# A change to a kernel

A Trainium2 kernel in raw Bass. Each change is traced through the code before it is run; then its result is given, and at the end why.

## The inputs

From the reference program:

~~~python
kernel_name = 'mk_conv_seq_d4_conv_nchw192_85d34d'
~~~

The reference program's inputs, by name, type and shape:

~~~text
x: float32 [4, 192, 56, 56]
L0_conv_bn_gamma: float32 [192]
L0_conv_bn_beta: float32 [192]
L0_conv_qkv_w: float32 [576, 192]
L0_conv_qkv_b: float32 [576]
L0_conv_dm_w: float32 [49, 64, 7, 7]
L0_conv_dm_b: float32 [49]
L0_conv_rel_bias: float32 [49, 6]
L0_conv_proj_w: float32 [192, 192]
L0_conv_proj_b: float32 [192]
L0_conv_c1_w: float32 [768, 192]
L0_conv_c1_b: float32 [768]
L0_conv_c2_w: float32 [192, 768]
L0_conv_c2_b: float32 [192]
L1_conv_wg1: float32 [32, 192]
L1_conv_bn2_g: float32 [32]
L1_conv_bn2_b: float32 [32]
L1_conv_bn2_m: float32 [32]
L1_conv_bn2_v: float32 [32]
L1_conv_wg2: float32 [32, 32]
L1_conv_bg2: float32 [32]
L1_conv_beta: float32 [1]
L1_conv_w1d: float32 [192, 192, 3]
L1_conv_b1d: float32 [192]
L1_conv_bn1_g: float32 [192]
L1_conv_bn1_b: float32 [192]
L1_conv_bn1_m: float32 [192]
L1_conv_bn1_v: float32 [192]
L2_conv_n1g: float32 [192]
L2_conv_n1b: float32 [192]
L2_conv_qkv_w: float32 [576, 192]
L2_conv_qkv_b: float32 [576]
L2_conv_temp: float32 [6, 1, 1]
L2_conv_rpb: float32 [225, 6]
L2_conv_proj_w: float32 [192, 192]
L2_conv_proj_b: float32 [192]
L2_conv_hft_w: float32 [192, 1, 3, 3]
L2_conv_hft_b: float32 [192]
L2_conv_n2g: float32 [192]
L2_conv_n2b: float32 [192]
L2_conv_fc1_w: float32 [768, 192]
L2_conv_fc1_b: float32 [768]
L2_conv_sgn_g: float32 [384]
L2_conv_sgn_b: float32 [384]
L2_conv_sg_w: float32 [384, 1, 3, 3]
L2_conv_sg_b: float32 [384]
L2_conv_fc2_w: float32 [192, 384]
L2_conv_fc2_b: float32 [192]
L3_conv_ln_w: float32 [192]
L3_conv_ln_b: float32 [192]
L3_conv_in_proj_w: float32 [384, 192]
L3_conv_conv_w: float32 [192, 1, 3, 3]
L3_conv_conv_b: float32 [192]
L3_conv_x_proj_w: float32 [4, 20, 192]
L3_conv_dt_proj_w: float32 [4, 192, 12]
L3_conv_dt_proj_b: float32 [4, 192]
L3_conv_A_log: float32 [4, 192, 4]
L3_conv_Ds: float32 [4, 192]
L3_conv_out_norm_w: float32 [192]
L3_conv_out_norm_b: float32 [192]
L3_conv_out_proj_w: float32 [192, 192]
~~~

## The kernel

This version passes the check below. Parts that the changes do not touch are left out, as marked.

~~~python
from contextlib import ExitStack
import numpy as np
import concourse.bass as bass
from concourse import mybir
ACT = mybir.ActivationFunctionType
ALU = mybir.AluOpType
AX = mybir.AxisListType
F32 = mybir.dt.float32
F32R = mybir.dt.float32r
BF16 = mybir.dt.bfloat16
NI, C, HW, W = 4, 192, 3136, 56
EPS = 1e-5
# ... lines 13 to 18 left out
class Prog:
# ... lines 20 to 38 left out
    def ve(self, fn, *waits):
        return self.op("vector", fn, *waits)
    def ac(self, fn, *waits):
        return self.op("scalar", fn, *waits)
    def po(self, fn, *waits):
# ... lines 44 to 147 left out
def at(t, p0, np_, off, *dims):
    if isinstance(t, Bank):
        return Spot(t, p0, np_, off, dims)
    if isinstance(t, tuple):
        t, off = t[0], t[1] + off
    width = 1
    for n in t.shape[1:]:
        width *= n
    return bass.AP(t, p0 * width + off, [[width, np_]] + [list(d) for d in dims])
# ... lines 157 to 177 left out
def tt(out, a, b, op):
    return Act(lambda e: e.tensor_tensor(real(out), real(a), real(b), op), 68 + 1.04 * size(out), pool=100 + 2.2 * size(out))
# ... lines 180 to 202 left out
class Ring:
    def __init__(self, psum, first):
        self.psum, self.first, self.holder = psum, first, [None] * len(first)
    def take(self):
        return Bank(self)
# ... lines 208 to 230 left out
        self.bank, self.p0, self.n, self.off, self.ap = bank, p0, n, off, [(0, n)] + [tuple(x) for x in dims]
# ... lines 232 to 245 left out
    t1 = p.dma(p.sem("n_ld1"), Z[:, :, :], d["c_z"])
    t2 = p.dma(p.sem("n_ld2"), ROW[:, :], d["c_row"], eng="gpsimd")
# ... lines 248 to 267 left out
class Norm:
# ... lines 269 to 287 left out
    def spread(self, kind, waits):
        p = self.p
        bank = self.spreads.take()
# ... lines 291 to 294 left out
    def parts(self, src, copy, *waits):
        (H, R), p = self.rows, self.p
        t1 = copy(H[:, :], src, *waits)
        return t1, p.ve(stt(R[:, :], src, self.k["Z"][:, 3, 0:1], H[:, :].bitcast(F32), ALU.mult, ALU.subtract), t1, self.rows_read)
    def __call__(self, tiles, centre, scale, ready, free=()):
        p = self.p
        p.strand = self.name
        mean = self.stats.take()
        t = self.sums(mean, tiles, range(len(tiles)), (*ready, mean, *self.k["in"]))
        t1, t2 = self.parts(mean[:, 0:224], lambda o, i, *w: p.ac(act(o, i, ACT.Copy), *w), t, self.parted)
        mean.give(t1, t2)
        variance = self.stats.take()
# ... lines 307 to 337 left out
def gated(p, X, gate, waits):
    p.strand, done = "gated", {}
    for j in range(7):
        for m in range(3):
            x = at(X, 0, 128, HW * m + 448 * j, (1, 448))
            done[j] = p.po(ts(x, x, gate[:, m:m + 1], 0.0, ALU.mult, ALU.add), *waits[j])
    return done
def first_norm(p, norms, k, X, x_ready, XN, xn_free, chunks):
    done = {}
    def norm(j):
        xn = lambda m: at(XN, 0, 128, m * HW + 448 * j, (1, 448))
        def centre(m, bank, t):
            return p.ve(tt(xn(m), at(X, 0, 128, m * HW + 448 * j, (1, 448)), bank[:, 0:448], ALU.subtract), t), xn(m)
# ... lines 351 to 356 left out
class Weights:
# ... lines 358 to 361 left out
    def make(self, w, *waits):
# ... lines 363 to 365 left out
        p.ve(tt(L[:, 0, :], w[:, 0, :], H[:, 0, :].bitcast(F32), ALU.subtract), t)
        for img in range(2):
            half = slice(64 * img, 64 * img + 64)
            self.ready = p.ve(tt(L[half, 1, :], w[half, 1 + img, :], H[half, 1, :].bitcast(F32), ALU.subtract))
        return self.ready
    def products(self, out, cols, img, x):
        (H, L, S), half = x, slice(64 * img, 64 * img + 64)
# ... lines 373 to 375 left out
class Parts:
# ... lines 377 to 380 left out
    def make(self, src, *waits, high=None, low=None):
        p = self.p
        high, low = high or p.ac, low or p.po
        k = self.n % len(self.slots)
        self.n += 1
        H, L, S = self.slots[k]
# ... lines 387 to 394 left out
        for img in range(2):
            t2 = low(tt(L[:, img, :], src(img), H[:, img, :].bitcast(F32), ALU.subtract), t, *read)
        for img in range(2):
            t3 = p.ve(tt(S[64 - 64 * img:128 - 64 * img, img, :], half(x, img), S[64 * img:64 * img + 64, img, :].bitcast(F32), ALU.subtract), t)
        return k, self.slots[k], (t, t2, t3)
MIX = ["0", "1", "2", "3", "4", "5", "6", "02", "46", "12", "35", "34", "56", "012", "3456"]
def layer0_qkv(p, ctx, outer, cm, d, PS, q_dram, v_dram):
# ... lines 402 to 437 left out
    for i in range(2):
        zero = p.po(ms(at(QS[i], 0, 128, 0, (29, 96), (28, 2)), 0.0))
# ... lines 440 to 446 left out
    bank = ring.take()
    t_av = p.pe([mm(bank[:, 0:2], swap[:, :], der[:, 4:6])], t_ag, swap_in, bank)
    t1 = p.ve(cp(der[:, 2:4], bank[:, 0:2]), t_av)
    bank.give(t1)
    t2 = p.ve(tt(der[:, 6:7], der[:, 4:5], der[:, 2:3], ALU.subtract), t1)
# ... lines 452 to 463 left out
    bank = ring.take()
# ... lines 465 to 472 left out
    t1 = p.ve(stt(der[:, 12:15], par[:, 4:7], par[:, 10:11], bank[:, 0:3], ALU.mult, ALU.add), t_b)
# ... lines 474 to 478 left out
    def parts(names, rows, wait):
        for name, r in zip(names, rows):
            t = p.ve(cp(DMH[:, MIX.index(name), :], dm(r)), wait)
            t = p.ve(tt(DML[:, MIX.index(name), :], dm(r), DMH[:, MIX.index(name), :].bitcast(F32), ALU.subtract), t)
        return t
    add = lambda o, a, b, *waits: p.po(tt(dm(o), dm(a), dm(b), ALU.add), *waits)
    t = parts(["0", "1", "2", "3", "4", "5", "6"], range(7), dm_in)
    t1 = add(8, 4, 6, add(7, 0, 2, dm_in))
    t1 = add(1, 1, 2, t, t1)
    t1 = add(2, 3, 5, t1)
    t1 = add(5, 5, 6, add(3, 3, 4, t1))
    t = parts(["02", "46", "12", "35", "34", "56"], [7, 8, 1, 2, 3, 5], t1)
    t1 = add(4, 3, 5, add(0, 0, 1, t))
# ... lines 492 to 495 left out
    for n in range(14):
        b, j = divmod(n, 7)
        k = n % 2
        x = lambda m: X[:, b, m * HW + 448 * j:m * HW + 448 * j + 448]
        p.strand = "norm"
        for m in range(3):
            c = 2 * (m == 2)
            tn = p.ve(ts(x(m), x(m), der[:, c:c + 1], der[:, 8 + c // 2:9 + c // 2], ALU.subtract, ALU.mult), x_in[b, m, 1], t_sc)
        kx, parts_x, tx = xs.make(x, tn)
        p.strand = "qk"
        for g in range(3):
            for img in range(2):
                bank = ring.take()
                free = stored_q[k]
                t = p.pe(W.products(bank[:, 0:448], slice(128 * g, 128 * g + 128), img, parts_x), t_w, *tx, bank, free)
                xs.read[kx] += (t,)
                for hd in range(2):
                    for lo in (0, 64):
                        out = at(QS[k], lo, 64, (6 * img + 2 * g + hd) * 232 + (lo == 0), (29, 8), (1, 28))
                        src = at(bank, 64 * hd, 64, int(lo == 0), (56, 8), (2, 28))
                        bias = der[64 * hd:64 * hd + 64, 12 + g:13 + g]
                        if hd:
                            t1 = p.ac(act(out, src, ACT.Identity, bias=bias), t, zero, t_bias, free)
                        else:
                            t2 = p.ve(ts(out, src, bias, None, ALU.add), t, zero, t_bias, free)
                bank.give(t1, t2)
        p.strand = "store"
        for img in range(2):
            stored_q[k] = p.dma(sem_q[k], q_dram[2 * b + img].rearrange("h p n -> p h n")[:, :, 232 * j:232 * j + 232], QS[k][:, img, :, :], t1, t2)
        p.strand = "v"
        for m in range(3):
            bank = ring.take()
            free = stored_v[k]
            if m < 2:
                fns = W.products(bank[:, 0:448], slice(384, 512), m, parts_x)
            else:
                fns = [mm(bank[64 * i:64 * i + 64, 0:448], wq[:, (0, 1 + i)[part], 512:576], x((i, 2)[part]), part == 0, part == 1)
                       for part in range(2) for i in range(2)]
            t = p.pe(fns, tn, *tx, t_w, bank, free)
            t1 = p.ac(act(VS[k][:, m, :], bank[:, 0:448], ACT.Identity, bias=der[:, 15 + (m == 2):16 + (m == 2)]), t, t_bias, free)
            bank.give(t1)
        xs.read[kx] += (t,)
        p.strand = "store"
        for dr, (r, m) in pair_rows(v_dram, b, j):
            stored_v[k] = p.dma(sem_v[k], dr, VS[k][r, m, :], t1)
        stored[b] = (*stored_q, *stored_v)
        if n == 8:
            b_in = [p.dma(sem_b[i], B[:, i, 87:59 * 29], q_dram[i, 0], t_mix, *stored[0]) for i in range(2)]
    p.strand = ""
    return DMH, DML, t_mix, stored, (B, z_b, sem_b, b_in)
def layer0_attention(p, ctx, cm, d, PS, mix, q_dram, v_dram, stored, qk, o_dram):
    nc, ident = p.nc, cm["ident"]
    WH, WL, t_mix = mix
    sb = lambda n, s, dt=F32: ctx.enter_context(nc.sbuf_tensor("la_" + n, s, dt))
    LG = sb("lg", [98, 32, 98])
    SP, TMP = [sb(f"sp{i}", [98, 2, 8, 28]) for i in range(2)], [sb(f"tmp{i}", [98, 392]) for i in range(2)]
    P0, P1, Q1, D1, D3 = (sb(n, [98, 392]) for n in ("p0", "p1", "q1", "d1", "d3"))
    Q0 = sb("q0", [98, 2, 8, 28])
    OS = [sb(f"os{i}", [128, 448]) for i in range(2)]
    ES = [sb(f"es{i}", [98, 8, 49]) for i in range(2)]
    EB = [sb(f"eb{i}", [98, 4 * 266]) for i in range(2)]
    stat = sb("stat", [98, 2, 3, 8])
    par, lb = sb("par", [128, 32]), sb("lb", [98, 18])
    BB, z_b, sem_b, first_in = qk
    B = [BB[:, i, :] for i in range(2)]
    SUM = {n: sb("s" + n, [128, 464]) for n in ("02", "13", "01", "23", "0123")}
    XQ = [[sb(f"x{n}{i}", [128, 16, 31], F32R) for n in "hl"] for i in range(3)]
    VT = sb("vt", [112, 56, 128])
    A = sb("a", [128, 112 * 98])
    VP, VS = lambda n, off, *dims: at(A, 0, n, off, *dims), 7 * 868
    conv_banks, t_banks, x_banks, w_banks = (Ring(PS, r) for r in ((0, 1, 2), (3, 4), (5, 6), (7,)))
    sem_v, sem_o, sem_p = p.sem("la_v"), [p.sem(f"la_o{i}") for i in range(2)], p.sem("la_p")
    units = [(b, h) for b in range(2) for h in range(6)]
    images = [(u, i) for u in range(12) for i in range(2)]
    p.strand = "start"
    par_in = p.dma(sem_p, par[:, :], d["l0_par"])
    t_lb = p.ve(ts(lb[:, 0:6], par[0:98, 13:19], par[0:98, 12:13], None, ALU.add), par_in)
    p.ve(ts(lb[:, 6:12], lb[:, 0:6], 2.0, None, ALU.mult), t_lb)
    t_lb = p.ve(ts(lb[:, 12:18], lb[:, 0:6], -4.0, None, ALU.mult), t_lb)
    z_x = [p.po(ms(at(t, 0, 128, 0, (31, 16), (30, 2)).bitcast(F32), 0.0)) for pair in XQ for t in pair][-1]
    z_e = [p.po(ms(t[:, :], 0.0)) for t in EB][-1]
    b_in, b_read = dict(enumerate(first_in)), [()] * 2
    x_read, sum_read = [z_b, None, None], {n: () for n in SUM}
    mixed = 0
    lg_done, lg_read = {}, None
    sp_read, tmp_read, d_read, q_read = [None] * 2, [None] * 2, [None] * 2, [None] * 2
    e_read = [z_e, z_e]
    a_done, a_read, vp_read, vt_done, vt_read, os_stored = {}, None, {}, {}, None, [None, None]
    def load(n):
        p.strand = "load"
        u, i = images[n]
        b, h = units[u]
        b_in[n] = p.dma(sem_b[n % 2], B[n % 2][:, 87:59 * 29], q_dram[2 * b + i, h], *b_read[n % 2], *stored[b])
    def mix_rows(n):
        nonlocal mixed
        quarter = lambda r: at(BB, 0, 128, 64 * 29 * (n % 2) + 29 * r, (116, 16), (1, 29))
        whole = lambda n: at(SUM[n], 0, 128, 0, (29, 16), (1, 29))
        sums = {"02": (quarter(0), quarter(2)), "13": (quarter(1), quarter(3)), "01": (quarter(0), quarter(1)),
                "23": (quarter(2), quarter(3)), "0123": (whole("01"), whole("23"))}
        made = {}
        for name in ("0", "2", "02", "1", "3", "13", "01", "23", "0123"):
            p.strand = "mix"
            if len(name) == 1:
                src, t = quarter(int(name)), b_in[n]
            else:
                x, y = sums[name]
                src = whole(name)
                t = made[name] = p.po(tt(src, x, y, ALU.add), b_in[n], *sum_read[name], *([made["23"]] if name == "0123" else []))
            k = mixed % 3
            mixed += 1
            hi, lo = (at(q, 0, 128, 1, (31, 16), (1, 29)) for q in XQ[k])
            t1 = p.ac(act(hi, src, ACT.Copy), t, x_read[k], z_x)
            t2 = p.po(tt(lo, src, hi.bitcast(F32), ALU.subtract), t1, x_read[k])
            if len(name) > 1:
                sum_read[name] = (t1, t2)
            if name == "0123":
                sum_read["01"], sum_read["23"] = (*sum_read["01"], t), (*sum_read["23"], t)
            if name == "23":
                b_read[n % 2] = (t1, t2)
            yield XQ[k], (t1, t2), k
    def convolve(n):
        nonlocal d_read, q_read
        u, img = images[n]
        b, h = units[u]
        parts = mix_rows(n)
        bias, bias2, bias4 = (lb[:, 6 * i + h:6 * i + h + 1] for i in range(3))
        def product(rows, in_order):
            q, tx, k = next(parts)
            p.strand = "conv"
            bank = conv_banks.take()
            dims, cols = (((31, 15), (1, 28)), 420) if in_order else (((31, 2), (62, 7), (1, 28)), 392)
            terms = [(w, x, i, row, c) for w, x in ((WH, q[0]), (WL, q[0]), (WH, q[1])) for i, row in enumerate(rows) for c in range(4)]
            fns = [mm(bank[0:98, 0:cols], w[:, MIX.index(row), 98 * c:98 * c + 98], at(x, 0, 128, 31 * i + c, *dims), f == 0, f + 1 == len(terms))
                   for f, (w, x, i, row, c) in enumerate(terms)]
            for f in range(0, len(fns), 12):
                t = p.pe(fns[f:f + 12], *tx, t_mix, bank)
            x_read[k] = t
            return bank, t
        flat = lambda t: t[:, :]
        halves = lambda t: at(t, 0, 98, 0, (196, 2), (1, 196))
        in_bank = lambda t, s: at(t, 0, 98, 28 * s, (28, 2), (56, 7), (1, 28))
        rows_of = lambda t, s: at(t, 0, 98, 224, (-196, 2), (1, 196)) if s else at(t, 0, 98, 0, (224, 2), (1, 196))
        out = lambda r: at(LG, 0, 98, 392 * r + 49 * img, (1568, 2), (98, 4), (1, 49))
        by_pair = lambda t: at(t, 0, 98, 0, (196, 2), (1, 4), (4, 49))
        k = n % 2
        def first(rows, s, b=None):
            bank, t = product(rows, True)
            for e, c in ((0, 8), (1, 7)):
                o, i = at(SP[s], 0, 98, 224 * e, (28, c), (1, 28)), at(bank, 0, 98, 28 * e, (56, c), (1, 28))
                waits = (t, t_lb, sp_read[s])
                t1 = p.ac(act(o, i, ACT.Copy) if b is None else act(o, i, ACT.Identity, bias=b), *waits)
            bank.give(t1)
            return t1
        ta = first(("2", "6"), 0)
        bank, t = product(("0", "4"), False)
        t1 = p.ve(tt(halves(TMP[0]), halves(bank), rows_of(SP[0], 0), ALU.add), t, ta, tmp_read[0])
        tp1 = sp_read[0] = p.ve(stt(halves(P1), halves(bank), bias, rows_of(SP[0], 1), ALU.add, ALU.add), t, ta, t_lb, *d_read)
        bank.give(tp1)
        bank, t = product(("02", "46"), False)
        tp0 = tmp_read[0] = p.ve(stt(flat(P0), bank[0:98, 0:392], bias, flat(TMP[0]), ALU.add, ALU.subtract), t, t1)
        bank.give(tp0)
        ta = first(("1", "5"), 1)
        bank, t = product(("3",), True)
        for e, c in ((0, 8), (1, 7)):
            tq0 = p.ve(tt(Q0[:, e, 0:c, :], at(bank, 0, 98, 28 * e, (56, c), (1, 28)), SP[1][:, e, 0:c, :], ALU.add), t, ta, *q_read)
        t1 = sp_read[1] = p.ve(tt(at(TMP[1], 0, 98, 0, (196, 2), (28, 7), (1, 28)), in_bank(bank, 1), SP[1][:, :, 0:7, :], ALU.add), t, ta, tmp_read[1])
        bank.give(t1)
        bank, t = product(("1", "35"), False)
        tq1 = tmp_read[1] = p.ve(tt(flat(Q1), bank[0:98, 0:392], flat(TMP[1]), ALU.subtract), t, t1, *q_read)
        bank.give(tq1)
        p.strand = "join"
        j1 = p.po(tt(flat(D1), flat(P0), flat(Q1), ALU.add), tp0, tq1, *d_read)
        j3 = p.po(tt(halves(D3), halves(P1), rows_of(Q0, 1), ALU.add), tp1, tq0)
        o0 = p.po(tt(out(0), by_pair(P0), at(Q0, 0, 98, 0, (224, 2), (1, 4), (4, 49)), ALU.add), lg_read)
        o2 = p.po(tt(out(2), by_pair(P1), by_pair(Q1), ALU.add), lg_read)
        ta = first(("12", "56"), 0, bias2)
        p.strand = "join"
        j1 = p.po(tt(halves(D1), halves(D1), rows_of(SP[0], 0), ALU.add), j1, ta)
        j3 = sp_read[0] = p.po(tt(halves(D3), rows_of(SP[0], 1), halves(D3), ALU.subtract), j3, ta)
        bank, t = product(("0", "34"), False)
        t1 = p.ve(stt(flat(TMP[0]), bank[0:98, 0:392], bias4, flat(D1), ALU.add, ALU.add), t, j1, tmp_read[0])
        o3 = p.ve(tt(out(3), by_pair(bank), by_pair(D3), ALU.add), t, j3, lg_read)
        bank.give(o3)
        bank, t = product(("012", "3456"), False)
        o1 = tmp_read[0] = p.ve(tt(out(1), by_pair(bank), by_pair(TMP[0]), ALU.subtract), t, t1, lg_read)
        bank.give(o1)
        d_read, q_read = (o1, o2), (o2,)
        lg_done[n] = (o1, o2)
    def softmax(u, py):
        nonlocal lg_read
        p.strand = f"softmax{py % 2}"
        bank = t_banks.take()
        t = lg_read = p.pe([tr(bank[0:98, 98 * j:98 * j + 98], LG[:, 4 * py + j, :], ident[0:98, 0:98]) for j in range(4)],
                           *lg_done[2 * u], *lg_done[2 * u + 1], bank)
        b = py % 2
        lg, es = at(bank, 0, 98, 0, (49, 8), (1, 49)), at(ES[b], 0, 98, 0, (49, 8), (1, 49))
        top, total, inv = (at(stat, 0, 98, b * 24 + 8 * i, (1, 8)) for i in range(3))
        wide = lambda i, q, n: at(stat, 0, 98, b * 24 + 8 * i + 4 * q, (1, n), (0, 7), (0, 7))
        t1 = p.ve(red(top, lg, ALU.max), t)
        t2 = p.ve(tt(es, lg, at(stat, 0, 98, b * 24, (1, 8), (0, 49)), ALU.subtract), t1)
        bank.give(t2)
        t3 = p.ac(act(es, es, ACT.Exp), t2)
# ... lines 698 to 704 stand in the diff
        p.strand = f"bands{py % 2}"
        for c in range(2 if py >= 2 else 1):
            bank = x_banks.take()
            n = 84 if c else 112
            e_read[q] = t = p.pe([tr(bank[0:n, 98 * j:98 * j + 98], at(EB[q], 0, 98, 266 * j + 14 * (7 + 8 * c - py), (1, n)),
                                     ident[0:98, 0:98]) for j in range(4)], put, bank, a_read, vp_read[u - u % 2])
            dst = at(A, 0, n, ((64 + 8 * (py - 2) if c else 8 * py) + 4 * q) * 98, (1, 392))
            if q == 0:
                t1 = p.ve(cp(dst, bank[0:n, 0:392]), t)
            else:
                t1 = p.ac(act(dst, bank[0:n, 0:392], ACT.Copy), t)
            a_done[q] = t1
            bank.give(t1)
        p.strand = f"softmax{py % 2}"
    def windows(u):
        nonlocal vt_read
        b, h = units[u]
        p.strand = "windows"
        free, done = (a_read, *stored[1]), [None, None]
        for i in range(2):
            v_in = p.dma(sem_v, at(A, 64 * i, 64, VS, (1, HW)), v_dram[2 * b + i][32 * h:32 * h + 64], *free)
        z = None
        for o, dims in ((0, ((868, 7), (1, 42))), (59 * 14, ((868, 7), (1, 42))), (42, ((14, 56), (1, 3))), (6 * 868 + 53, ((14, 56), (1, 3)))):
            z = p.po(ms(VP(128, o, *dims), 0.0), z, *free)
        for n, cols, src, dst in ((7, 8, 0, 3), (6, 3, 8, 11), (6, 3, 5, 868)):
            t = p.ac(act(VP(128, 42 + dst, (868, n), (14, 56), (1, cols)), VP(128, VS + src, (8, n), (56, 56), (1, cols)), ACT.Copy), v_in, *free)
        for g in range(14):
            bank = x_banks.take()
            wins = range(4 * g, 4 * g + 4)
            part = [(w, 112 if w < 49 else 84) for w in wins]
            tw = p.pe([tr(bank[0:m, 128 * i:128 * i + 128], VP(128, w % 7 * 868 + w // 7 * 112, (1, m)), ident[:, :]) for i, (w, m) in enumerate(part)],
                      t, z, bank, vt_read)
            for m in sorted({m for _, m in part}):
                js = [i for i, (_, k) in enumerate(part) if k == m]
                src = at(bank, 0, m, 128 * js[0], (1, 128 * len(js)))
                dst = at(VT, 0, m, 128 * wins[js[0]], (1, 128 * len(js)))
                if g % 2:
                    tg = p.ve(cp(dst, src), tw)
                else:
                    tg = p.ac(act(dst, src, ACT.Copy), tw)
            bank.give(tg)
            done[g % 2] = tg
        vp_read[u], vt_done[u] = tw, done
    def apply(u):
        nonlocal a_read, vt_read
        b, h = units[u]
# ... lines 751 to 757 stand in the diff
                for c in range(2):
                    for g, (i, ty) in enumerate(four):
                        n, lo = (112, 84)[c], 16 * c
                        fns.append(mm(bank[32 * g:32 * g + 32, 64 * tx + lo:64 * tx + 64],
                                      at(VT, 0, n, 128 * ((ty + c) * 7 + tx) + 64 * i + 32 * (h % 2), (1, 32)),
                                      at(A, 0, n, 64 * c * 98 + 49 * i + 7 * ty + tx, (98, 64 - lo)), c == 0, c == 1))
            t = p.pe(fns, *vt_done[u - u % 2], a_done[0], a_done[1], bank, os_stored[r % 2])
            o, n = OS[r % 2], 32 * len(four)
            t1 = p.ac(act(at(o, 0, n, 0, (56, 8), (8, 7), (1, 8)), at(bank, 0, n, 0, (8, 8), (64, 7), (1, 8)), ACT.Copy), t, os_stored[r % 2])
            bank.give(t1)
            for g, (i, ty) in enumerate(four):
                os_stored[r % 2] = p.dma(sem_o[r % 2], o_dram[2 * b + i, 32 * h:32 * h + 32, 448 * ty:448 * ty + 448], o[32 * g:32 * g + 32, :], t1)
        a_read = vt_read = t
    for u in range(12):
        if u % 2 == 0:
            windows(u)
        for n in (2 * u, 2 * u + 1):
            convolve(n)
            if n + 2 < 24:
                load(n + 2)
        for py in range(8):
            softmax(u, py)
        apply(u)
    p.strand = ""
    return os_stored
def layer0_mlp(p, ctx, cm, d, PS, o_dram, o_stored, x0_dram, gate, X):
    nc, ident = p.nc, cm["ident"]
    sb = lambda n, s, dt=F32: ctx.enter_context(nc.sbuf_tensor("m_" + n, s, dt))
    p.strand = "start"
    NS = 4
    wp, w2 = sb("wp", [128, 3, 192]), sb("w2", [128, 6, 64])
    XS, OI = [sb(f"x{i}", [128, 3, 448]) for i in range(NS)], [sb(f"o{i}", [128, 3, 448]) for i in range(3)]
    W1, WP = Weights(p, ctx, "m_w1", 768), Weights(p, ctx, "m_wp", 192)
    W2H, W2L = sb("w2h", [128, 6, 128], F32R), sb("w2l", [128, 6, 128], F32R)
    xs, os_ = Parts(p, ctx, "m_px", 2), Parts(p, ctx, "m_po", 1)
    H, HH, HL = sb("h", [128, 12, 448]), sb("hh", [128, 12, 448], F32R), sb("hl", [128, 12, 448], F32R)
    w1 = at(H, 0, 128, 0, (768, 3), (1, 768))
    w2r = at(H, 0, 128, 2304, (128, 6), (1, 128))
    wg = sb("wg", [128, 3, 32])
    wd = sb("wd", [128, 3, 192])
    wg2 = sb("wg2", [128, 64])
    par = sb("par", [128, 40])
    con = sb("con", [128, 256])
    G = sb("g", [128, 448])
    gsum = sb("gsum", [64, 2, 7])
    XP = sb("xp", [128, 2, 3, 49])
    FI = sb("fi", [128, 2, 49])
    sm = sb("sm", [128, 160])
    out_banks, p_banks, h_banks, g_banks = (Ring(PS, range(*r)) for r in ((0, 3), (3, 4), (4, 7), (7, 8)))
    sem_w = [p.sem(f"m_w{i}") for i in range(9)]
    sem_x, sem_i = [p.sem(f"m_x{i}") for i in range(NS)], [p.sem(f"m_i{i}") for i in range(3)]
    sem_s = [p.sem(f"m_s{i}") for i in range(NS)]
    PB, C1B, C2B, BN2, BG2, BETA, BN1, B1D, CHID, EPSC = 0, 2, 8, 10, 14, 15, 16, 24, 26, 28
    x_read, o_read, x_stored = [()] * NS, [()] * 3, [None] * NS
    loaded_x, loaded_o = {}, {}
    xd = d["x"].rearrange("b c h w -> b c (h w)")
    def chunk(n, m, r=slice(0, 128)):
        return at(X, r.start, r.stop - r.start, HW * m + 448 * n, (1, 448)) if n < 7 else XS[n % NS][r, m, :]
    def load(n):
        p.strand = "load"
        b, j = divmod(n, 7)
        s, so = n % NS, n % 3
        for dr, (r, m) in pair_rows(o_dram, b, j):
            loaded_o[n] = p.dma(sem_i[so], OI[so][r, m, :], dr, *o_read[so], *o_stored)
        for dr, (r, m) in pair_rows(xd, b, j):
            loaded_x[n] = p.dma(sem_x[s], chunk(n, m, r), dr, *(() if b == 0 else (*x_read[s], x_stored[s])))
    wp_in = p.dma(sem_w[0], wp[:, :, :], d["m_wp"])
    load(0)
    p.strand = "start"
    w1_in = p.dma(sem_w[2], w1, d["m_w1"])
    par_in = p.dma(sem_w[1], par[:, 0:32], d["m_par"])
    w2_in = (p.dma(sem_w[3], w2r, d["m_w2"][:, :, 0:128]), p.dma(sem_w[8], w2[:, :, :], d["m_w2"][:, :, 128:192]))
    load(1)
    p.strand = "start"
    wg_in = p.dma(sem_w[4], wg[:, :, :], d["m_wg"])
    con_in = p.dma(sem_w[5], con[:, :], d["m_con"])
    wd_in = p.dma(sem_w[6], wd[:, :, :], d["m_wd"])
    wg2_in = p.dma(sem_w[7], wg2[:, :], d["m_wg2"])
    load(2)
    p.strand = "start"
# ... lines 838 to 840 left out
    t_w2 = p.ve(tt(W2L[:, :, :], w2r, W2H[:, :, :].bitcast(F32), ALU.subtract), t)
    A2, S2, A1, S1 = 32, 33, 34, 36
    t1 = p.ac(act(sm[:, 0:1], par[:, BN2 + 3:BN2 + 4], ACT.Sqrt, bias=par[:, EPSC:EPSC + 1]), par_in)
    t1 = p.ac(act(sm[:, 1:3], par[:, BN1 + 6:BN1 + 8], ACT.Sqrt, bias=par[:, EPSC:EPSC + 1]))
    t2 = p.ve(rcp(sm[:, 4:7], sm[:, 0:3]), t1)
# ... lines 846 to 849 left out
    p.ve(tt(par[:, S2:S2 + 1], par[:, BN2 + 1:BN2 + 2], sm[:, 8:9], ALU.subtract), t4)
    t_bn = p.ve(tt(par[:, S1:S1 + 2], par[:, BN1 + 2:BN1 + 4], sm[:, 9:11], ALU.subtract))
    x1_done, h_done, h_read = {}, {}, [(t_w2,)] * 12
    def proj(n):
# ... lines 854 to 857 left out
        for m in (2, 0, 1):
            bank = p_banks.take()
# ... lines 860 to 869 left out
    def c1(n):
# ... lines 871 to 873 left out
        for i in range(12):
            p.strand = "c1"
            m, img = divmod(i, 2)
            bank = h_banks.take()
# ... lines 878 to 882 left out
            t3 = p.po(tt(HL[:, i, :], H[:, i, :], HH[:, i, :].bitcast(F32), ALU.subtract), t2, *h_read[i])
            h_done[n, i] = (t1, t2, t3)
        xs.read[k] += (t,)
    def c2(n):
        p.strand = "c2"
        s = n % NS
        out = {m: out_banks.take() for m in (0, 1, 2)}
# ... lines 890 to 902 left out
    def stats(n, x0_done):
# ... lines 904 to 909 left out
        bank = g_banks.take()
# ... lines 911 to 915 left out
        t1 = p.ac(act(G[0:64, :], bank[0:64, 0:448], ACT.Relu, bias=par[0:64, S2:S2 + 1], scale=par[0:64, A2:A2 + 1],
                      accum_out=gsum[:, b, j:j + 1]), t, t_bn)
# ... lines 918 to 926 left out
    def gates(b, t_sum, t_g):
        p.strand = "stats"
        bank = g_banks.take()
        GM, XG, XQ, PM, SI, MK, IDX, YS, Y2 = 0, 1, 2, 3, 4, 5, 80, 84, 88
        t1 = p.ve(red(sm[0:64, GM:GM + 1], gsum[:, b, :], ALU.add), t_g)
        t2 = p.pe([mm(bank[0:64, 0:1], wg2[0:64, :], sm[0:64, GM:GM + 1])], t1, wg2_in, bank)
        if b == 0:
# ... lines 934 to 938 left out
            t8 = p.ve(ts(sm[0:32, PM:PM + 1], sm[0:32, PM:PM + 1], 12582912.0, 12582912.0, ALU.add, ALU.subtract), t7)
# ... lines 940 to 964 left out
        t2 = p.ve(red(sm[:, YS:YS + 3], at(G, 0, 128, 0, (49, 3), (1, 49)), ALU.add), t1)
# ... lines 966 to 999 left out
def window_attention(p, ctx, cm, k3, d, XN, xn_done, PS, b):
# ... lines 1001 to 1030 left out
    for t, n in [(QW[i], 1920) for i in range(2)] + [(VW[i], 1920) for i in range(2)] + \
                [(KX[i], 5952) for i in range(2)] + [(VB[i], 768) for i in range(2)] + [(OC, 372), (SC, 124)]:
        z = p.po(ms(at(t, 0, 128, 0, (1, n)), 0.0))
    t_zero = z
    bank = ring.take()
# ... lines 1036 to 1045 left out
    t1 = p.ve(tt(der[:, 0:6], par[:, QB:QB + 6], bank[:, 0:6], ALU.add), t_b)
# ... lines 1047 to 1059 left out
    e_read, et_read, vb_read = [(), ()], [None, None], [None, None]
# ... lines 1061 to 1065 left out
    def qkv(w, t, m):
# ... lines 1067 to 1069 left out
        bank = ring.take()
# ... lines 1071 to 1094 left out
    def carry(w):
# ... lines 1096 to 1098 left out
        for T, n, ln, lo, dst in ((KX, 12, 496, 372, 0), (QW, 30, 64, 48, 0), (VW, 30, 64, 48, 0)):
            sz = 124 if T is KX else 16
            pool_done = p.po(ts(at(T[b], 0, 128, 0, (ln, n), (1, sz)), at(T[a], 0, 128, lo, (ln, n), (1, sz)),
                                1.0, 0.0, ALU.mult, ALU.add), pool_done, *ready[w], *buf_read[b])
            if w == 8:
                l = 310 if T is KX else 40
                pool_done = p.po(ms(at(T[b], 0, 128, l, (ln, n), (1, ln - l)), 0.0), pool_done)
        carried[a] = pool_done
        return pool_done
    def scores(n):
# ... lines 1109 to 1112 left out
        for slots in ((0, 1), (2,)):
            bank, lo, cols = ring.take(), 256 * slots[0], 256 * len(slots)
            t = p.pe([mm(at(bank, 64 * g, 64, 256 * m - lo, (1, 256)), QW[b][:, m, 128 * i + 64 * g:128 * i + 64 * g + 64],
                         at(KX[b], 0, 128, m * 1984 + 6 * (2 * i + g), (496, 4), (62, 8), (1, 8))) for m in slots for g in range(2)],
                     *ready[w], *e_read[s], bank)
            t1 = p.ve(tt(e[:, lo:lo + cols], bank[:, 0:cols], BS[:, lo:lo + cols], ALU.add), t, bs_in, *e_read[s])
            bank.give(t1)
        t1 = p.ve(red(top[:, s, :], rows, ALU.max), t1)
        t2 = p.ve(tt(rows, rows, at(top, 0, 128, 12 * s, (1, 12), (0, 64)), ALU.subtract), t1)
# ... lines 1122 to 1124 left out
    def sums(n):
# ... lines 1126 to 1130 left out
        t3 = p.po(tt(HA[:, :, :], half(e, 0, 32, 64), half(e, 32, 32, 64), ALU.add), exp_done[n], ha_read)
        for k in (16, 8):
            t3 = p.po(tt(half(HA, 0, k, 32), half(HA, 0, k, 32), half(HA, k, k, 32), ALU.add), t3)
        ha_read = summed[n] = p.ve(red(SU[s][:, :], half(HA, 0, 8, 32), ALU.add), t3, su_read[s])
    def turn(n):
# ... lines 1136 to 1138 left out
        for lo, cnt in ((0, 4), (4, 2)):
            bank = ring.take()
# ... lines 1141 to 1143 left out
            e_read[s] = (t, summed[n])
            bank.give(t1)
        bank = ring.take()
# ... lines 1147 to 1169 left out
    def fold(w, t):
# ... lines 1171 to 1174 left out
        t1 = p.ve(tt(ON[:, :, 0:124], o(0, 124), OC[:, :, :], ALU.add), t, t_zero, carry_done, fold_done)
        t2 = p.ac(act(ON[:, :, 124:372], o(124, 248), ACT.Copy), t1, fold_done)
# ... lines 1177 to 1186 left out
        t8 = p.ve(tt(RL[0:12, 0:n], RI[0:12, 0:n], RH[0:12, 0:n].bitcast(F32), ALU.subtract), t7)
        for m in range(3):
            bank = ring.take()
# ... lines 1190 to 1225 left out
class Padded:
    def __init__(self, p, ctx, name, slots, ring):
        self.t, self.ring = ctx.enter_context(p.nc.sbuf_tensor(name, [128, slots, ring * 58], F32)), ring
        self.zero = p.po(ms(at(self.t, 0, 128, 0, (58, slots * ring), (57, 2)), 0.0))
# ... lines 1230 to 1244 left out
def refine_and_mlp(p, ctx, cm, k3, d, X, O, o_ready, PS, x2_dram, z_dram, b):
# ... lines 1246 to 1272 left out
    bank = mm_banks.take()
# ... lines 1274 to 1298 left out
    def project(j):
# ... lines 1300 to 1302 left out
        for m in range(3):
            ring = mm_banks if m < 2 else spreads
            bank = ring.take()
# ... lines 1306 to 1312 left out
        for m, bank in enumerate(got):
            p_done[j] = p.ac(act(at_o(m, j), bank[:, 0:448], ACT.Identity, bias=par[:, (m == 2):(m == 2) + 1]), t, par_in)
            bank.give(p_done[j])
    def pools(j):
# ... lines 1317 to 1319 left out
        add = lambda out, x, y, *waits: p.po(tt(out, x, y, ALU.add), *waits)
        scale = lambda t, n, f, w: p.po(ts(v(t, 0, (1, n)), v(t, 0, (1, n)), f, 0.0, ALU.mult, ALU.add), w)
# ... lines 1322 to 1338 left out
        for m in range(3):
            out = at(A.t, 0, 128, m * 24 * 58 + 8 * j % 24 * 58 + 1, (58, 8), (2, 28), (1, 2))
            a_done[j] = p.ve(stt(out, at_o(m, j, (56, 8), (2, 28), (1, 2)), 3.0, v(T2, 224 * m, (28, 8), (1, 28), (0, 2)),
                                 ALU.mult, ALU.subtract), t, A.zero, dw_a.get(j - 2))
        pool_read = a_done[j]
    def refine(j):
        for m in range(3):
            p.strand = "refine"
            bank = dw_banks.take()
# ... lines 1348 to 1352 left out
            t2 = p.po(tt(SG, SG, at_o(m, j), ALU.mult), t1)
            x1_done[j] = sg_tiles.read[k] = p.po(tt(at_x(m, j), at_x(m, j), SG, ALU.add), t2)
    def norm_x(j, ready):
        def centre(m, bank, t):
            return p.ve(tt(at_o(m, j), at_x(m, j), bank[:, 0:448], ALU.subtract), t), at_o(m, j)
# ... lines 1358 to 1365 left out
    def fc1(name, img, m, j, dst, *free):
        p.strand = name
        bank = mm_banks.take()
        t = p.pe(W1.products(bank[:, 0:448], slice(128 * m, 128 * m + 128), img, parts[j]), *xn_parts[j], t_w1, bank, *free)
        t1 = p.ac(act(dst, as_rows(bank) if len(dst.ap) == 3 else bank[:, 0:448], ACT.Gelu, bias=b1[:, m:m + 1]), t, t_b, *free)
# ... lines 1371 to 1373 left out
    def halves(j):
# ... lines 1375 to 1381 left out
        def by_pool(i, bank, t_, op):
# ... lines 1383 to 1386 left out
            spread_read = p.po(tt(z, z, at(SP, 0, 128, 0, (56, 8), (1, 56)), op), spread_in)
            return z, m
        def centre(i, bank, t_):
            z, _ = by_pool(i, bank, t_, ALU.subtract)
# ... lines 1391 to 1396 left out
    def gates(j):
        for img in range(2):
            g = gate_of(img, j)
            for m in range(3):
                p.strand = "gate"
                bank = dw_banks.take()
# ... lines 1403 to 1407 left out
                t1 = d_tiles.read[k] = p.po(tt(g[:, m, :], g[:, m, :], D, ALU.mult), t1, z1_done[j, img, m])
            p.strand = "fc2"
            for part in range(2):
                bank = mm_banks.take()
# ... lines 1412 to 1425 left out
    def weights_in(part, *waits):
# ... lines 1427 to 1429 left out
        bank = mm_banks.take()
# ... lines 1431 to 1441 left out
    def in_proj(part, j, out, func, *free):
        p.strand = "xz"[part] + "_in"
        for m in range(3):
            bank = mm_banks.take()
# ... lines 1446 to 1462 left out
    def convolve(j):
        p.strand = "conv"
        for m in range(3):
            bank = dw_banks.take()
# ... lines 1467 to 1496 left out
def selective_scan(p, ctx, cm, d, U, Y, u_ready, PS, b):
    nc, ident = p.nc, cm["ident"]
    sb = lambda n, s, dt=F32: ctx.enter_context(nc.sbuf_tensor(f"ss{b}_" + n, s, dt))
    S = 784
# ... lines 1501 to 1518 left out
    t1 = p.ve(cp(WH[:, :, :], WR), wd_in)
    t_wd = p.ve(tt(WL[:, :, :], WR, WH[:, :, :].bitcast(F32), ALU.subtract), t1)
    t1 = p.ac(act(par[:, 8:40], par[:, 8:40], ACT.Exp), par_in)
# ... lines 1522 to 1524 left out
    for i in range(2):
        t_z = p.po(ms(XD[i][:, :].bitcast(F32), 0.0), t_z)
# ... lines 1527 to 1531 left out
    def x_dbl(img):
        j = len(made[img])
        p.strand = "x_dbl"
        bank = halves.take()
# ... lines 1536 to 1540 left out
        t1 = p.ac(act(xd[0:48, cols], one(bank, 0, 48, 448), ACT.Copy), t, t_z)
        t2 = p.ac(act(bc[0:32, cols], one(bank, 64, 32, 448), ACT.Copy), t)
        t3 = p.ve(tt(xd[64:112, cols], one(bank, 0, 48, 448), xd[0:48, cols].bitcast(F32), ALU.subtract), t1)
        t4 = p.ve(tt(rr[32:64, :], one(bank, 64, 32, 448), bc[0:32, cols], ALU.subtract), t2, rr_read[j % 2])
        bank.give(t3, t4)
        t5 = p.ve(cp(bc[32:64, cols], rr[32:64, :]), t4)
        t6 = rr_read[j % 2] = p.ve(tt(bc[64:96, cols], rr[32:64, :], bc[32:64, cols], ALU.subtract), t5)
# ... lines 1548 to 1557 left out
    def step_size(q, k, m, c, need):
        g, col = q % 2, 2 * k + (m == 2)
        for h in range(2):
            p.strand = "step"
            bank = halves.take()
# ... lines 1563 to 1571 left out
        t2 = p.ac(act(r[:, :], ZB[g][:, :], ACT.Relu, bias=par[:, 48:49], scale=-1.0), t1, r_read[g])
# ... lines 1573 to 1575 left out
        for h in range(2):
            t5 = p.po(tt(as_image(DU[g], h), as_image(DT[g], h), image(U, m * HW, k, c, h), ALU.mult), t4, du_read[g])
# ... lines 1578 to 1587 left out
    def states(x, k, m, c, n, g, t_dt, t_du, need):
# ... lines 1589 to 1594 left out
        bank = b_tiles.take()
        t = spread(bank, k, m, c, n, 0, *need, bank)
        t1 = p.ve(tt(tile(bank), DU[g][:, :], tile(bank), ALU.mult), t, t_du)
# ... lines 1598 to 1607 left out
        bank = c_tile.take()
# ... lines 1609 to 1611 left out
        h_read[h] = cs_read[s] = p.po(tt(HC[q], HS[h][:, :], CS[s][:, :], ALU.mult), scanned, t3, hc_read[q], t_wd)
        return h_read[h]
    def add(x0, k, m, c, parts):
        p.strand = "add"
        for h in range(2):
            bank = halves.take()
# ... lines 1618 to 1644 left out
def scan_output(p, ctx, cm, k3, d, Y, y_ready, PS, x2_dram, z_dram, out, b, following):
# ... lines 1646 to 1673 left out
    def norm_y(j):
        y = lambda m: at(Y, 0, 128, m * HW + 448 * j, (1, 448))
        def centre(m, bank, t):
            return p.ve(tt(y(m), y(m), bank[:, 0:448], ALU.subtract), t), y(m)
# ... lines 1678 to 1682 left out
    def project(j, y_done):
        p.strand = "out"
        s = j % 4
        for m in range(3):
            bank = ring.take()
# ... lines 1688 to 1717 left out
def network(nc, d, out):
# ... lines 1719 to 1724 left out
    with ExitStack() as ctx:
# ... lines 1726 to 1732 left out
        PS = ctx.enter_context(nc.psum_tensor("PS", [128, 8, 512], F32))
# ... lines 1734 to 1780 left out
def pack_l0(i):
# ... lines 1782 to 1800 left out
    for po in range(2):
        for dx in range(8):
            if 0 <= dx - po < 7:
                dmw[dx % 2, :, :, dx // 2, po, :] = dm[:, :, :, dx - po].transpose(1, 2, 0)
# ... lines 1805 to 1945 left out
~~~

## The check

Each version is built for the chip and then run in the instruction-level simulator with its race detector on. The run must end, and the outputs must be finite and agree with the reference within bounds. A version can fail by a data race, a semaphore race, a deadlock, NaN or inf, wrong values, a read of memory that it has not written, or a refusal by the build. The simulator fills memory that was never written with NaN and refuses most reads of bytes that still belong to an earlier tile. The race detector takes semaphore waits and drains, with what follows from them, as order. Queue order serves between TensorE's matmuls and transposes, except in the row-tile case below; on another engine it does not order a compute instruction's write after an earlier compute instruction's read, whatever the distance. It also counts as data races, when nothing orders them, two engines on one PSUM bank and 32-partition quadrant, reads included; two matmuls from different row tiles of one tiling mode into one bank and quadrant; and two Pool instructions in which different Q7 cores both read or both write the same 16 partitions, the cores being counted from each operand's start partition. A wait on an engine's compute instruction covers its earlier compute instructions. Most reads of SBUF or PSUM bytes last written under another tensor's name are refused, padding included.

## Change 1, to the kernel above

~~~diff
--- before.py
+++ after.py
@@ -698,7 +698,7 @@
         t4 = p.ve(red(total, es, ALU.add), t3)
         t5 = p.ve(rcp(inv, total), t4)
         for q in range(2):
-            put = p.ve(tt(at(EB[q], 0, 98, 98 + 4 * q, (267, 4), (14, 7), (1, 7)), at(ES[b], 0, 98, 196 * q, (49, 4), (7, 7), (1, 7)),
+            put = (p.ve, p.po)[q](tt(at(EB[q], 0, 98, 98 + 4 * q, (267, 4), (14, 7), (1, 7)), at(ES[b], 0, 98, 196 * q, (49, 4), (7, 7), (1, 7)),
                           wide(2, q, 4), ALU.mult), t5, e_read[q])
             bands(u, py, q, put)
     def bands(u, py, q, put):
@@ -751,7 +751,7 @@
         p.strand = "apply"
         strips = [(i, ty) for i in range(2) for ty in range(7)]
         for r in range(4):
-            bank = w_banks.take()
+            bank = (w_banks if u < 11 else conv_banks).take()
             four = strips[4 * r:4 * r + 4]
             fns = []
             for tx in range(7):
~~~

### Trace

1. Hunk 1: `put` in `softmax` runs on VectorE for q=0 and on Pool for q=1. It reads `ES[b]` columns 196 to 391 and `stat` inv entries 4 to 7, and writes `EB[1]`. Hunk 2: at u=11 the four `apply` banks come from `conv_banks` (0, 1, 2) instead of `w_banks` (7).

2. Is the Pool operand form legal? Output `(267, 4), (14, 7), (1, 7)` starts at 98+4=102; its last element is 102+801+84+6=993, inside 1064. The inputs are SBUF `ES` and `stat`, each with three free dims on partitions 0 to 97. The Trainium skill's PSUM page bars GpSimd from PSUM, and no operand is there. All three start at partition 0, so each Q7 core keeps its own partitions.

3. Are the Pool reads ready? `t3` writes exp into `ES[b]`, `t4` waits on `t3`, `t5 = p.ve(rcp(inv, total), t4)` waits on `t4`, and put waits on `t5`. Both inputs are complete by then.

4. Is `EB[1]` safe? At py=0, u=0, `e_read[1]` is `z_e`, the memset. Later it is the last PE transpose of the preceding bands call; at py=2 this is the c=1 transpose, which covers c=0. PE transposes wait on `put`. This closes in both directions, on the first trip, py=3 and py=7.

5. Who next overwrites what the Pool put reads? For py=0, b=0, the next user of `ES[0]` and of `stat` offset 0 is py=2. There `t2 = p.ve(tt(es, lg, ...), t1)` writes all 392 columns of `ES[0]`, and `t5` rewrites inv. `t2` waits on `t1`, a VectorE reduction, which waits on the PE transpose `t`. Formerly put(py=0, q=1) was itself on VectorE, ahead of `t1`, so the wait on `t1` covered it. With put on Pool, that cover is gone.

6. Does another path join Pool to this write? The transpose `t` waits on `*lg_done[2 * u]`, `*lg_done[2 * u + 1]` and `bank`. The bank was released by VectorE `t2` of an earlier softmax. None names put. The only consumer of put is the `bands` transpose, and its completion goes to `e_read[1]`, which is awaited by the next put into `EB[1]`, not by `t1` or `t2`.

7. Could PE order supply the path? If PE took instructions exactly as written, bands(py=0, q=1) would wait on put, then the py=2 transpose would follow that wait, and VectorE would inherit it. But the two sit in different strands: `bands{py % 2}` and `softmax{py % 2}`, and every Act carries a cost, with a separate `pool=` cost. The `Prog` lines that place strands are left out. Printed costs give the Pool put 100+2.2*196, about 531 ns, against 272 ns on VectorE. The bands transpose is blocked meanwhile, while the py=2 softmax transpose has its LG data and bank. With strands interleaved, that transpose may precede the bands wait, leaving `t1` and `t2` with no edge from Pool.

8. The same hole recurs at py=3 over `ES[1]`, at py=7, and into the next u, where py=0 overwrites what py=6 read. Some instances may gain an edge from a `conv` VectorE wait on a later Pool result, such as `j1`; nothing guarantees one for each. At least one uncovered pair is enough.

9. Hunk 2: are banks 0 to 2 free at u=11? Every `product` bank is given after its reader, and `take()` carries that into the matmul waits through `bank`. The output is 128 partitions by 448 fp32, 1792 of 2048 bytes. Each tx group runs c=0 then c=1 before the next tx on the same quadrant, so a clear of written-bits does not cut an open sum. r=3 uses two strips and reads 64 partitions, as many as it writes.

10. What of the next phase, whose `out_banks` are 0 to 2? `load` waits on `*o_stored`, whose DMAs follow the ScalarE copies of these banks, and the MLP data flows from those loads. Hunk 2 leads to no fault.

11. Forecast: the strongest finding is the anti-dependence on `ES[b]` and `stat` inv between the Pool put and the VectorE writes two softmax rows later. It depends on unseen strand placement; strict source order would close it through PE. The timed strands make reordering likely, so the expected first failure is a data race on SBUF.

Verdict before the run: it fails with a data race (chance of passing: 30 in 100).

### Result

The version failed with a data race.

~~~text
RaceCondition: Single-core race (core 0)
WRITE(la_es0) without proper synchronization with prior op READ(la_es0) which is Pool instruction #101, but this WRITE is only synchronized with Pool instructions through #98.
Prior Instruction I-50202 :  PL TensorTensor wait:S[done_vector]>=372 out=[dt.float32@la_eb1_set+102:[[1064, 98], [267, 4], [14, 7], [1, 7]]] in=[dt.float32@la_es0_set+196:[[392, 98], [1, 196]], dt.float32@la_stat_set+20:[[48, 98], [1, 4], [0, 7], [0, 7]]] op=AluOpType.mult  update:S[done_gpsimd]++1
Current Instruction I-28927 : DVE TensorTensor wait:S[done_vector]>=375 out=[dt.float32@la_es0_set:[[392, 98], [1, 392]]] in=[dt.float32@PS_set+1536:[[4096, 98], [1, 392]], dt.float32@la_stat_set:[[48, 98], [1, 8], [0, 49]]] op=AluOpType.subtract  update:S[done_vector]++1
Prior Instruction Traceback:
  File
~~~

## Trying a fix

Step 5 found it: Pool #101 is the q=1 `put` (`la_eb1` +102, `la_es0` +196, `la_stat` +20); the racing WRITE is `t2`, ordered only through Pool #98. `t2` needs that `put` as a wait, for both buffers; `t5` then follows `t2`. The traceback is cut.

~~~diff
--- before.py
+++ after.py
@@ -581,4 +581,5 @@
     sp_read, tmp_read, d_read, q_read = [None] * 2, [None] * 2, [None] * 2, [None] * 2
     e_read = [z_e, z_e]
+    es_read = [None, None]
     a_done, a_read, vp_read, vt_done, vt_read, os_stored = {}, None, {}, {}, None, [None, None]
     def load(n):
@@ -693,5 +694,5 @@
         wide = lambda i, q, n: at(stat, 0, 98, b * 24 + 8 * i + 4 * q, (1, n), (0, 7), (0, 7))
         t1 = p.ve(red(top, lg, ALU.max), t)
-        t2 = p.ve(tt(es, lg, at(stat, 0, 98, b * 24, (1, 8), (0, 49)), ALU.subtract), t1)
+        t2 = p.ve(tt(es, lg, at(stat, 0, 98, b * 24, (1, 8), (0, 49)), ALU.subtract), t1, es_read[b])
         bank.give(t2)
         t3 = p.ac(act(es, es, ACT.Exp), t2)
@@ -699,5 +700,5 @@
         t5 = p.ve(rcp(inv, total), t4)
         for q in range(2):
-            put = (p.ve, p.po)[q](tt(at(EB[q], 0, 98, 98 + 4 * q, (267, 4), (14, 7), (1, 7)), at(ES[b], 0, 98, 196 * q, (49, 4), (7, 7), (1, 7)),
+            put = es_read[b] = (p.ve, p.po)[q](tt(at(EB[q], 0, 98, 98 + 4 * q, (267, 4), (14, 7), (1, 7)), at(ES[b], 0, 98, 196 * q, (49, 4), (7, 7), (1, 7)),
                           wide(2, q, 4), ALU.mult), t5, e_read[q])
             bands(u, py, q, put)
~~~

`es_read[b]` ends each softmax as the Pool `put`, so the next `t2` on that buffer waits for its reads, and `t3`, `t4` and `t5` inherit the order before inv is rewritten. The wait points to an older instruction, so no cycle arises, and no space is added. The q=0 read stays covered by `t1`. The remaining risk is a fault at u=11 in `conv_banks`, or in the left-out scheduling, that the first race hid; a pass is likely. Chance of passing: 88 in 100.

The patched version passed the check.

The run confirms that the added wait cures the reported race in the simulator; the patched version was not run on a chip. It gives up the overlap of the Pool `put` with the next `t2` on the same buffer. Both hunks' aims stay. The forecast's "stays covered by `t1`" for q=0 is likely, since strand placement is left out. Hunk 2 passed together with hunk 1 and no run tested it alone.

## Why change 1 failed

The deciding rule is the check's: a write on another engine than an earlier read must be ordered after it by semaphore waits or drains and what follows from them, and a wait that reaches only older Pool work does not serve. The Trainium skill's architecture overview calls unsynchronised concurrent access a real hazard.

Before the change both multiplies were on VectorE, ahead of `t1`, so the wait on `t1` covered their reads. With the change, a chip has no such order either: a late Pool read could take new logits in place of exponentials. This version was not run on a chip.

The trace in hindsight. Steps 5 and 6 decided it: the right buffer, reader, writer and missing cover. Step 4 is false in "at py=2 this is the c=1 transpose": the put at py=2 waits on the py=1 `bands` call, where `range(2 if py >= 2 else 1)` gives only c=0; in the first trip the c=1 transpose is first awaited at py=3. The closure of `EB[1]` stands. Step 8 claims recurrence "into the next u" without proof: that transpose waits on `lg_done`, whose `o2` is a Pool instruction and may cover the py=6 put, depending on placement. Step 7 rested on left-out strand placement; the result settles that an uncovered pair exists. The patched version keeps hunk 2's bank change, so step 10's finding of no fault there agrees with the simulator's pass.

To carry over. When one instruction moves to another engine, list the buffers it reads and writes and check that waits or drains, with what follows from them, order it against each conflicting access before and after it, since a wait on the old engine no longer covers it by itself.
